# A change to a kernel

A Trainium2 kernel in raw Bass. Each change is traced through the code before it is run; then its result is given, and at the end why.

## The inputs

The reference program's inputs, by name, type and shape:

~~~text
L0_attn_a_hidden_states: float32 [2, 1024, 256]
L0_attn_a_Wq: float32 [256, 256]
L0_attn_a_bq: float32 [256]
L0_attn_a_Wk: float32 [256, 256]
L0_attn_a_bk: float32 [256]
L0_attn_a_Wv: float32 [256, 256]
L0_attn_a_bv: float32 [256]
L0_attn_a_Wo: float32 [256, 256]
L0_attn_a_bo: float32 [256]
L0_attn_b_wq: float32 [256, 256]
L0_attn_b_wk: float32 [256, 64]
L0_attn_b_wv: float32 [256, 64]
L0_attn_b_wo: float32 [256, 256]
L0_ffn_w_gate: float32 [256, 1024]
L0_ffn_w_up: float32 [256, 1024]
L0_ffn_w_down: float32 [1024, 256]
~~~

## The kernel

This version passes the check below. Parts that the changes do not touch are left out, as marked.

~~~python
from contextlib import ExitStack
import concourse.bass as bass
from concourse import mybir
F32 = mybir.dt.float32
BF16 = mybir.dt.bfloat16
ALU = mybir.AluOpType
ACT = mybir.ActivationFunctionType
AX = mybir.AxisListType
P = 128
BATCH, SEQ, D = 2, 1024, 256
TOKENS = BATCH * SEQ
TILES = TOKENS // P
BT = SEQ // P
DK = D // P
HEADS, HD = 32, 8
# ... lines 16 to 20 left out
INNER = 1024
BANK = 512
HALF = SEQ // BANK
GH = 4
GPB = HEADS // GH
GROUPS = BATCH * GPB
PARTS = 3
Q_PART = (0, 0, 1, 1, 0, 2)
K_PART = (0, 1, 0, 1, 2, 0)
ROWS = HD * len(Q_PART)
MROW = ROWS + 8
PAR = 64
UNITS = HALF * BT
# ... lines 34 to 39 stand in the diff
    return [(kind, kt + kind - qh * (BANK // P)) for kind in (0, 1)
            if kt + kind < BT and (kt + kind) // (BANK // P) == qh]
MASKED_UNITS = [u for u in range(UNITS) if masked_blocks(u)]
MPG = len(MASKED_UNITS)
def hybrid_kernel(nc, x_in, wq_a, bq_a, wk_a, bk_a, wv_a, bv_a, wo_a, bo_a,
                  wq_b, wk_b, wv_b, wo_b, w_gate, w_up, w_down, out):
    ctx = ExitStack()
    with ctx:
        def sb(name, shape, dt=F32):
            return ctx.enter_context(nc.sbuf_tensor(name, shape, dt))
        def sem(name):
            return ctx.enter_context(nc.semaphore(name))
# ... lines 52 to 58 left out
        ctx_rows = [dram(f"ctx_rows{a}", (GROUPS, GH, VW, SEQ), F32) for a in range(2)]
        inv_rows = [dram(f"inv_rows{a}", (BATCH, HEADS, SEQ), F32) for a in range(2)]
# ... lines 61 to 86 left out
        mres2 = sb("mres2", [P, HALF, CPH])
        nought = sb("nought", [P, HALF, CPH])
        mparts = sb("mparts", [P, HALF, 2, PARTS, CPH // 2], BF16)
# ... lines 90 to 131 stand in the diff
        x_loaded = [sem(f"x_loaded{b}") for b in range(BATCH)]
# ... lines 133 to 139 stand in the diff
        mrow_loaded = sem("mrow_loaded")
        ctx_stored = sem("ctx_stored")
        sums_loaded = sem("sums_loaded")
        inv_stored = sem("inv_stored")
        ctx_loaded = [sem(f"ctx_loaded{i}") for i in range(2)]
        out_stored = sem("out_stored")
        const_ready = sem("const_ready")
        area_set = sem("area_set")
        ln_stats, ln_mv, ln_sd, ln_rstd, ln_xn = (sem(s) for s in ("ln_stats", "ln_mv", "ln_sd", "ln_rstd", "ln_xn"))
        ln_tr, ln_evac = sem("ln_tr"), sem("ln_evac")
        proj_ready, hi_done, rest_done, mid_done, lo_done = (
            sem(s) for s in ("proj_ready", "hi_done", "rest_done", "mid_done", "lo_done"))
        v_ready, v_done = sem("v_ready"), sem("v_done")
        vaug_ready = sem("vaug_ready")
        max_ready, max_used = sem("max_ready"), sem("max_used")
        cols_ready, split_done, mparts_ready = sem("cols_ready"), sem("split_done"), sem("mparts_ready")
        mT_ready, mT_copied = sem("mT_ready"), sem("mT_copied")
        st_ready, exp_done, masked, pv_done, ctx_copied = (
# ... lines 158 to 164 stand in the diff
        QUARTERS = [
            [(0, 0, P), (0, 1, P), (1, 0, P), (1, 1, P)],
            [(0, 0, P), (0, 1, P), (1, 0, KV_HEADS * HD)],
        ]
        PCH = [2 * len(q) for q in QUARTERS]
        PBASE = [0, BATCH * PCH[0]]
        VCH = [BT // 2, 1]
        VBASE = [0, BATCH * VCH[0]]
        SD = 16 * len(Q_PART)
        NQ = [len(q) for q in QUARTERS]
# ... lines 175 to 180 stand in the diff
        @block.sync
        def _(sp):
            for b in range(BATCH):
# ... lines 184 to 198 left out
            def store_stacks(a, b):
                for j, (w, m, rows) in enumerate(QUARTERS[a]):
                    n = QBASE[a] + b * NQ[a] + j
                    sp.wait_ge(lo_done, PBASE[a] + b * PCH[a] + 2 * j + 2)
                    for blk, part in enumerate((Q_PART, K_PART)[w]):
                        if a == 1 and w == 1:
                            dst = k_stacks_b[b * GPB:(b + 1) * GPB, blk * HD:(blk + 1) * HD, :]
                        else:
# ... lines 207 to 213 stand in the diff
                    qs = (q_stacks, q_stacks_b)[a]
                    sp.dma_start(q[lo:lo + ROWS, buf, par::2, :],
# ... lines 216 to 225 left out
            def load_st_stack(a, g, buf):
                if not isinstance(g, int) or g >= 2 or a:
                    sp.wait_ge(st_ready, GH * UNITS * (GROUPS * a + g - 1))
                load_stack(a, g, buf, q_st, k_st, st_loaded[buf])
# ... lines 230 to 245 left out
            def group(a, g, buf, first=False, ahead=2):
                if ahead >= 2:
                    load_max_stack(a, g + 2, buf)
                if ahead >= 1:
                    load_st_stack(a, g + 1, 1 - buf)
                if not first:
                    store_ctx(a, g - 1, 1)
                move_max(a, g, buf, 1)
# ... lines 254 to 304 stand in the diff
            sp.wait_ge(out_stored, 16 * (TILES // 2))
        @block.tensor
        def _(pe):
            def norm_transpose(k, b):
                n = 2 * k + b
                for tp in range(BT // 2):
                    pe.wait_ge(ln_xn, BT * n + 2 * tp + 2)
                    if 4 * n + tp >= 2:
                        pe.wait_ge(ln_evac, 4 * n + tp - 1)
                    for t in range(2):
                        for d in range(DK):
                            mm = pe.transpose(psum[:, 6 + tp % 2, (t * DK + d) * P:(t * DK + d + 1) * P],
                                              xn[:, 2 * tp + t, d * P:(d + 1) * P], ident[:])
                    mm.then_inc(ln_tr, 1)
# ... lines 319 to 324 stand in the diff
                        if n >= 4:
                            pe.wait_ge(rest_done, n - 3)
                        for k in range(DK):
                            mm = pe.matmul(psum[0:rows, n % 4, :], w_a[a][w][:, k, m * P:m * P + rows],
# ... lines 329 to 333 left out
                for v in range(VCH[a]):
                    n = VBASE[a] + b * VCH[a] + v
                    if n >= 2:
                        pe.wait_ge(v_done, n - 1)
                    for t in range(per):
                        tok = b * SEQ + (v * per + t) * P
                        for k in range(DK):
# ... lines 341 to 347 stand in the diff
                if c == 0:
# ... lines 349 to 356 left out
                else:
                    pieces, at = [], 0
                    while at < SEQ:
                        key = ((tile - 1) * P + at) % SEQ
# ... lines 361 to 370 stand in the diff
                if not isinstance(g, int) or n >= 1:
# ... lines 372 to 402 left out
            def group(a, g, buf, first=False, ahead=True):
                for u in range(UNITS):
# ... lines 405 to 408 left out
                    scores(a, g, buf, u, 0)
# ... lines 410 to 437 stand in the diff
                    for w, base, done in ((wg, 0, gate_ready), (wu, 2, up_ready)):
                        if n >= 2:
                            pe.wait_ge(hid_done, n - 1)
                        for k in range(DK):
                            mm = pe.matmul(psum[:, base + r % 2, :], w[:, k, cols],
                                           xnT[:, k, c * BANK:(c + 1) * BANK], start=(k == 0), stop=(k == DK - 1))
                        mm.then_inc(done, 1)
            def down(f, c):
# ... lines 446 to 464 stand in the diff
                    max_scores(a, 0, 0, c)
# ... lines 466 to 468 left out
                with pe.Fori(0, (GROUPS - 2) // 2) as i:
                    group(a, 2 * i + 1, 1)
# ... lines 471 to 489 stand in the diff
                n = 2 * k + b
                act.wait_ge(ln_mv, n + 1)
                if n == 0:
                    act.wait_ge(const_ready, 1)
                act.activation(std[:], mv[:, :, 1], ACT.Sqrt, bias=eps[:]).then_inc(ln_sd, 1)
            def copy_transposed(k, b):
                n = 2 * k + b
                for tp in range(BT // 2):
                    act.wait_ge(ln_tr, 4 * n + tp + 1)
# ... lines 499 to 514 stand in the diff
                            act.activation(dst, psum[0:rows, n % 4, :], ACT.Identity,
                                           bias=bqk[:, w, m:m + 1]).then_inc(hi_done, 1)
# ... lines 517 to 526 stand in the diff
            def exps(a, g, u):
                G = GROUPS * a + g
                if not isinstance(g, int) or UNITS * G + u >= PRING:
                    act.wait_ge(pv_done, UNITS * G + u - PRING + 1)
# ... lines 531 to 534 left out
            def copy_ctx(a, g, qh):
# ... lines 536 to 539 left out
                act.copy(ctx_sb[:, qh, :], psum[:, PV_BANK, :]).then_inc(ctx_copied, 1)
            def group(a, g, first=False):
                for u in range(UNITS):
                    exps(a, g, u)
                    if u == 0 and not first:
# ... lines 545 to 590 stand in the diff
                    ins = dve.bn_stats(stats[:, t, :], x[:, b * BT + t, :])
                ins.then_inc(ln_stats, 1)
# ... lines 593 to 604 left out
            def copy_v(a, b):
                for v in range(VCH[a]):
                    n = VBASE[a] + b * VCH[a] + v
                    dve.wait_ge(v_ready, n + 1)
                    bank = psum[:, 4 + n % 2, :]
                    if a == 0:
                        dve.tensor_tensor(
                            vsb[:, b * GPB:(b + 1) * GPB, 2 * v:2 * v + 2, :].rearrange("p g k c -> p k g c"),
                            bank.rearrange("p (k g c) -> p k g c", k=2, g=GPB),
                            bv_rows[:].rearrange("p (o g c) -> p o g c", o=1, g=GPB).to_broadcast((P, 2, GPB, GH * HD)),
                            ALU.add).then_inc(v_done, 1)
                    else:
# ... lines 617 to 632 stand in the diff
                            dve.wait_ge(lo_done, n - 1)
                        if a == 0:
                            dve.scalar_tensor_tensor(out=resid[0:rows, n % 2, :], in0=psum[0:rows, n % 4, :],
                                                     scalar=bqk[:, w, m:m + 1], in1=hi, op0=ALU.add,
                                                     op1=ALU.subtract).then_inc(rest_done, 1)
                        else:
# ... lines 639 to 653 stand in the diff
                G = GROUPS * a + g
                col = (head % 2) * (CPH // 2) + (head // 2) * (BT // HALF) + qt
                if r == 0 and (not isinstance(g, int) or G >= 1):
                    dve.wait_ge(mparts_ready, HALF * (G - 1) + qh + 1)
                dve.wait_ge(max_ready, CHUNKS * G + c + 1)
# ... lines 659 to 678 left out
            def group(a, g, ahead=True):
                for u in range(UNITS):
                    if ahead:
                        maxima(a, g + 1, 2 * u)
                        maxima(a, g + 1, 2 * u + 1)
                    if u == 3:
# ... lines 685 to 764 stand in the diff
            pool.wait_ge(area_set, 1)
            pool.affine_select(out=ident[:], in_=ident[:], compare_op=ALU.not_equal, fill=1.0, base=0,
                               pattern=[[-1, P]], channel_multiplier=1).then_inc(split_done, 1)
            pool.wait_ge(split_done, 1)
# ... lines 769 to 785 stand in the diff
                else:
                    src = src.rearrange("p k (h d) -> p k h d", h=1).to_broadcast((P, BT, GH, HD))
                pool.tensor_copy(vaug[:, buf, :, :, 0:HD], src).then_inc(vaug_ready, 1)
# ... lines 789 to 821 left out
            def group(a, g, buf, ahead=True):
                for u in range(UNITS):
                    if a == 1 and u in MASKED_UNITS:
                        mask_probs(a, g, u)
                    if u == 1:
                        split_max(a, g, 1)
                    if u == 4 and ahead:
                        extend_v(a, g + 1, 1 - buf)
                    if u == 9 and ahead:
                        split_max(a, g + 1, 0)
# ... lines 832 to 835 left out
            pool.wait_ge(area_set, 3)
            pool.affine_select(out=band[:], in_=band[:], compare_op=ALU.is_gt, fill=0.0, base=WINDOW,
                               pattern=[[0, 2], [-1, 2 * P]], channel_multiplier=1).then_inc(area_set, 1)
            pool.wait_ge(area_set, 4)
            pool.memset(band[:, 0, 0:P], 0.0)
# ... lines 841 to 853 stand in the diff
                with pool.Fori(0, (GROUPS - 2) // 2) as i:
                    group(a, 2 * i + 1, 1)
# ... lines 856 to 872 left out
    for i, (shape, dtype) in enumerate(_OUTS):
# ... lines 874 to 878 left out
~~~

## The check

Each version is built for the chip and then run in the instruction-level simulator with its race detector on. The run must end, and the outputs must be finite and agree with the reference within bounds. A version can fail by a data race, a semaphore race, a deadlock, NaN or inf, wrong values, a read of memory that it has not written, or a refusal by the build. The simulator fills memory that was never written with NaN and refuses most reads of bytes that still belong to an earlier tile.

## Change 1, to the kernel above

~~~diff
--- before.py
+++ after.py
@@ -34,6 +34,8 @@
 CHUNKS = GH * BT
 CPH = CHUNKS // HALF
 PRING = 4
+AREA = 23552
+TWO_ONES = 1.0019378662109375
 VW = 32
 def masked_blocks(unit):
     qh, kt = divmod(unit, BT)
@@ -90,42 +92,44 @@
         mT = sb("mT", [CPH * PARTS, HALF, P], BF16)
         sums = sb("sums", [P, BATCH, 2 * P])
         isums = sb("isums", [P, BATCH, 2 * P])
-        area = sb("area", [P, 24576])
-        top = [0]
-        def carve(n_bytes, shape, dt):
-            size = 4 if dt == F32 else 2
+        area = sb("area", [P, AREA])
+        def carve(at, shape, dt):
             n = 1
-            for s in shape:
-                n *= s
-            a = top[0]
-            top[0] += n * size // 4
-            v = area[:, a:top[0]]
+            for size in shape:
+                n *= size
+            end = at + n * (4 if dt == F32 else 2) // 4
+            assert end <= AREA, end
+            v = area[:, at:end]
             if dt != F32:
                 v = v.bitcast(dt)
             names = "abcd"[:len(shape)]
             return v.rearrange("p (" + " ".join(names) + ") -> p " + " ".join(names),
-                               **{names[i]: shape[i] for i in range(len(shape))})
-        q_max, q_st = (carve(0, [2, GH, SEQ], BF16) for _ in range(2))
-        k_max, k_st = (carve(0, [2, GH // 2, SEQ], BF16) for _ in range(2))
-        vaug = carve(0, [2, BT, GH, VW], F32)
-        probs = carve(0, [PRING, GH, BANK], F32)
-        ctx_sb = carve(0, [HALF, BANK], F32)
-        parts = ctx_top = None
-        attention_top = top[0]
-        top[0] = attention_top - HALF * BANK - PRING * GH * BANK
-        parts = carve(0, [2, PARTS, SEQ], BF16)
-        resid = carve(0, [2, BANK], F32)
-        top[0] = attention_top - HALF * BANK - PRING * GH * BANK
-        ctxn = carve(0, [2, DK, BANK], F32)
-        inv = carve(0, [2, DK, BANK], F32)
-        top[0] = 0
-        hid = carve(0, [2, INNER // P, BANK], F32)
-        gated = carve(0, [2, BANK], F32)
-        mag = carve(0, [4, BANK], F32)
-        wins = carve(0, [6, BANK], BF16)
-        tally = carve(0, [4, BANK], BF16)
-        tally2 = carve(0, [4, BANK], BF16)
-        assert top[0] <= 24576 and attention_top <= 24576, (top[0], attention_top)
+                               **dict(zip(names, shape))), end
+        probs, at = carve(0, [PRING, GH, BANK], F32)
+        ctx_sb, at = carve(at, [HALF, BANK], F32)
+        ones_at = at
+        k_max, at = carve(at, [2, GH // 2, SEQ], BF16)
+        k_st, at = carve(at, [2, GH // 2, SEQ], BF16)
+        vaug_at = at
+        vaug, at = carve(at, [2, BT, GH, VW], F32)
+        q_st_at = at
+        q_st, at = carve(at, [2, GH, SEQ], BF16)
+        q_max_at = at
+        q_max, at = carve(at, [2, GH, SEQ], BF16)
+        q_max_end = at
+        hid, at = carve(0, [2, INNER // P, BANK], F32)
+        gated, at = carve(at, [2, BANK], F32)
+        mag, at = carve(at, [4, BANK], F32)
+        wins, at = carve(at, [6, BANK], BF16)
+        tally, at = carve(at, [4, BANK], BF16)
+        tally2, at = carve(at, [4, BANK], BF16)
+        assert at <= q_st_at
+        parts, at = carve(q_st_at, [2, PARTS, SEQ], BF16)
+        resid, at = carve(at, [2, BANK], F32)
+        assert at <= q_max_at
+        ctxn, at = carve(q_max_at, [2, DK, BANK], F32)
+        inv, at = carve(at, [2, DK, BANK], F32)
+        assert at <= q_max_end
         psum = ctx.enter_context(nc.psum_tensor("psum", [P, 8, BANK], F32))
         T_BANK = psum[:, 7, :].bitcast(BF16)
         PV_BANK = 6
@@ -133,7 +137,7 @@
         w_loaded = [sem("wa_loaded"), sem("wb_loaded")]
         wf_loaded = sem("wf_loaded")
         bias_loaded = sem("bias_loaded")
-        stacks_stored = sem("stacks_stored")
+        stacks_stored = [sem(f"stacks_stored{i}") for i in range(2)]
         max_loaded = [sem(f"max_stack_loaded{i}") for i in range(2)]
         st_loaded = [sem(f"stack_loaded{i}") for i in range(2)]
         mrow_stored = sem("mrow_stored")
@@ -158,7 +162,7 @@
             sem(s) for s in ("st_ready", "exp_done", "masked", "pv_done", "ctx_copied"))
         isums_ready, ctxn_ready, o_ready = sem("isums_ready"), sem("ctxn_ready"), sem("o_ready")
         turn_started, mask_started = sem("turn_started"), sem("mask_started")
-        x_biased, x_updated = sem("x_biased"), sem("x_updated")
+        x_biased, x_attended, x_fed = sem("x_biased"), sem("x_attended"), sem("x_fed")
         gate_ready, up_ready, silu_done, hid_done, mag_done, wins_done, tally_done, tally2_done, sparse_done, down_ready = (
             sem(s) for s in ("gate_ready", "up_ready", "silu_done", "hid_done", "mag_done", "wins_done",
                              "tally_done", "tally2_done", "sparse_done", "down_ready"))
@@ -175,6 +179,8 @@
         QBASE = [0, BATCH * NQ[0]]
         w_a = [[wqkvo[0], wqkvo[1], wqkvo[2], wqkvo[3]], [wqo_b[0], wkv_b[0], wkv_b[1], wqo_b[1]]]
         STACK_DMAS = 64
+        def stored(slot, pairs):
+            return SD * ((pairs + 1 - slot) // 2)
         def loads(G, buf):
             return STACK_DMAS // 2 * (G - buf) + STACK_DMAS
         block = ctx.enter_context(nc.Block())
@@ -207,7 +213,7 @@
                             stacks = ((q_stacks, k_stacks), (q_stacks_b, None))[a][w]
                             g0 = b * GPB + m * (P // HD // GH)
                             dst = stacks[g0:g0 + P // HD // GH, :, blk * HD:(blk + 1) * HD, :]
-                        sp.dma_start(dst, parts[0:rows, n % 2, part, :]).then_inc(stacks_stored, 16)
+                        sp.dma_start(dst, parts[0:rows, n % 2, part, :]).then_inc(stacks_stored[n % 2], 16)
             def load_stack(a, g, buf, q, keys, done):
                 for par in range(2):
                     lo = PAR * par
@@ -254,51 +260,62 @@
                 store_ctx(a, g, 0)
                 if ahead >= 1:
                     move_max(a, g + 1, 1 - buf, 0)
+            def store_inverses(a, b):
+                sp.dma_start(sums[:, b, :],
+                             ctx_rows[a][b * GPB:(b + 1) * GPB, :, HD, :].rearrange(
+                                 "g i (s c) -> g i s c", c=2 * P)).then_inc(sums_loaded, 16)
+                sp.wait_ge(isums_ready, BATCH * a + b + 1)
+                sp.dma_start(inv_rows[a][b].rearrange("h (s c) -> h s c", c=2 * P),
+                             isums[:, b, :]).then_inc(inv_stored, 16)
+                sp.wait_ge(inv_stored, 16 * (BATCH * a + b + 1))
+            def load_ctx(a, b):
+                for c in (HALF * b, HALF * b + 1):
+                    qh = c % HALF
+                    if c >= 2:
+                        sp.wait_ge(o_ready, 8 * a + 2 * (c - 1))
+                    for m in range(DK):
+                        g0 = b * GPB + m * (GPB // DK)
+                        hs = HEADS // DK
+                        sp.dma_start(ctxn[:, c % 2, m, :],
+                                     ctx_rows[a][g0:g0 + GPB // DK, :, 0:HD, qh * BANK:(qh + 1) * BANK]
+                                     ).then_inc(ctx_loaded[c % 2], 16)
+                        sp.dma_start(inv[:, c % 2, m, :],
+                                     inv_rows[a][b, m * hs:(m + 1) * hs, qh * BANK:(qh + 1) * BANK].rearrange(
+                                         "h (o t) -> h o t", o=1).to_broadcast((hs, HD, BANK))
+                                     ).then_inc(ctx_loaded[c % 2], 16)
             for a in range(2):
                 store_stacks(a, 0)
-                sp.wait_ge(stacks_stored, SD * (QBASE[a] + NQ[a]))
-                sp.wait_ge(area_set, 5 + a)
+                for i in range(2):
+                    sp.wait_ge(stacks_stored[i], stored(i, QBASE[a] + NQ[a]))
+                sp.wait_ge(area_set, 5 + 2 * a)
                 load_max_stack(a, 0, 0)
-                load_st_stack(a, 0, 0)
                 load_max_stack(a, 1, 1)
                 store_stacks(a, 1)
-                sp.wait_ge(stacks_stored, SD * (QBASE[a] + BATCH * NQ[a]))
+                for i in range(2):
+                    sp.wait_ge(stacks_stored[i], stored(i, QBASE[a] + BATCH * NQ[a]))
+                sp.wait_ge(area_set, 6 + 2 * a)
+                load_st_stack(a, 0, 0)
                 move_max(a, 0, 0, 0)
                 group(a, 0, 0, first=True)
-                with sp.Fori(0, (GROUPS - 4) // 2) as i:
+                with sp.Fori(0, GPB // 2) as i:
+                    group(a, 2 * i + 1, 1)
+                    group(a, 2 * i + 2, 0)
+                sp.wait_ge(ctx_stored, 16 * (HALF * (GROUPS * a + GPB) + 1))
+                store_inverses(a, 0)
+                with sp.Fori(GPB // 2, (GROUPS - 4) // 2) as i:
                     group(a, 2 * i + 1, 1)
                     group(a, 2 * i + 2, 0)
                 group(a, GROUPS - 3, 1)
                 group(a, GROUPS - 2, 0, ahead=1)
+                sp.wait_ge(max_ready, CHUNKS * GROUPS * (a + 1))
+                load_ctx(a, 0)
                 group(a, GROUPS - 1, 1, ahead=0)
                 store_ctx(a, GROUPS - 1, 1)
                 sp.wait_ge(ctx_stored, 16 * HALF * GROUPS * (a + 1))
-                for b in range(BATCH):
-                    sp.dma_start(sums[:, b, :],
-                                 ctx_rows[a][b * GPB:(b + 1) * GPB, :, HD, :].rearrange(
-                                     "g i (s c) -> g i s c", c=2 * P)).then_inc(sums_loaded, 16)
-                for b in range(BATCH):
-                    sp.wait_ge(isums_ready, BATCH * a + b + 1)
-                    sp.dma_start(inv_rows[a][b].rearrange("h (s c) -> h s c", c=2 * P),
-                                 isums[:, b, :]).then_inc(inv_stored, 16)
-                for c in range(BATCH * HALF):
-                    b, qh = divmod(c, HALF)
-                    if c == 0:
-                        sp.wait_ge(inv_stored, 16 * BATCH * (a + 1))
-                    if c >= 2:
-                        sp.wait_ge(o_ready, 8 * a + 2 * (c - 1))
-                    for m in range(DK):
-                        g0 = b * GPB + m * (GPB // DK)
-                        sp.dma_start(ctxn[:, c % 2, m, :],
-                                     ctx_rows[a][g0:g0 + GPB // DK, :, 0:HD, qh * BANK:(qh + 1) * BANK]
-                                     ).then_inc(ctx_loaded[c % 2], 16)
-                        hs = HEADS // DK
-                        sp.dma_start(inv[:, c % 2, m, :],
-                                     inv_rows[a][b, m * hs:(m + 1) * hs, qh * BANK:(qh + 1) * BANK].rearrange(
-                                         "h (o t) -> h o t", o=1).to_broadcast((hs, HD, BANK))
-                                     ).then_inc(ctx_loaded[c % 2], 16)
+                store_inverses(a, 1)
+                load_ctx(a, 1)
             for c in range(TILES // 2):
-                sp.wait_ge(x_updated, 8 * 3 + c + 1)
+                sp.wait_ge(x_fed, 8 + c + 1)
                 b, t = divmod(2 * c, BT)
                 sp.dma_start(out[b, t * P:(t + 2) * P, :].rearrange("(t p) d -> p t d", p=P),
                              x[:, 2 * c:2 * c + 2, :]).then_inc(out_stored, 16)
@@ -319,6 +336,8 @@
             def project(a, b):
                 pe.wait_ge(w_loaded[a], 64)
                 pe.wait_ge(ln_evac, 4 * (4 * a + b) + 4)
+                if a == 1:
+                    pe.wait_ge(hid_done, 8 * (3, 4)[b])
                 for j, (w, m, rows) in enumerate(QUARTERS[a]):
                     for half in range(HALF):
                         n = PBASE[a] + b * PCH[a] + 2 * j + half
@@ -341,7 +360,7 @@
                             mm = pe.matmul(psum[:, 4 + n % 2, t * width:(t + 1) * width], xnT[:, k, tok:tok + P],
                                            w_a[a][2][:, k, :], start=(k == 0), stop=(k == DK - 1))
                     mm.then_inc(v_ready, 1)
-            def max_scores(a, g, buf, c):
+            def max_scores(a, g, buf, c, split=False):
                 qh, r = divmod(c, CPH)
                 head, qt = divmod(r, BT // HALF)
                 tile, n = qh * (BT // HALF) + qt, CHUNKS * (GROUPS * a + g) + c
@@ -361,10 +380,17 @@
                         size = min(BANK - at % BANK, SEQ - key)
                         pieces.append((at, key, size))
                         at += size
-                for at, key, size in pieces:
-                    mm = pe.matmul(slot[:, at:at + size], q, keys[:, key:key + size], start=True, stop=True,
-                                   skip_group_check=True)
-                mm.then_inc(max_ready, 1)
+                def multiply(some):
+                    for at, key, size in some:
+                        mm = pe.matmul(slot[:, at:at + size], q, keys[:, key:key + size], start=True, stop=True,
+                                       skip_group_check=True)
+                    return mm
+                def rest():
+                    multiply([p for p in pieces if p[0] >= BANK]).then_inc(max_ready, 1)
+                multiply([p for p in pieces if p[0] < BANK])
+                if split:
+                    return rest
+                rest()
             def turn_max(a, g, qh):
                 n = HALF * (GROUPS * a + g) + qh
                 pe.wait_ge(mparts_ready, n + 1)
@@ -410,28 +436,34 @@
                     scores(a, g, buf, u, 1)
                     if ahead:
                         max_scores(a, g + 1, 1 - buf, 2 * u)
+                        second = max_scores(a, g + 1, 1 - buf, 2 * u + 1, split=True)
                     scores(a, g, buf, u, 2)
                     if ahead:
-                        max_scores(a, g + 1, 1 - buf, 2 * u + 1)
+                        second()
                     scores(a, g, buf, u, 3)
                     if u:
                         times_v(a, g, buf, u - 1)
                     elif not first:
                         times_v(a, g - 1, 1 - buf, UNITS - 1)
-            def project_out(a):
-                for c in range(BATCH * HALF):
+            def project_out(a, b):
+                if b == 0:
+                    pe.wait_ge(ctx_copied, HALF * GROUPS * (a + 1))
+                for c in (HALF * b, HALF * b + 1):
                     pe.wait_ge(ctxn_ready, 4 * a + c + 1)
                     for pair in range(2):
-                        n = 8 * a + 2 * c + pair
-                        if n % 8 >= 2:
-                            pe.wait_ge(x_updated, 16 * a + n % 8 - 1)
+                        n = 2 * (c % HALF) + pair
+                        if n >= 2:
+                            pe.wait_ge(x_attended, 8 * a + 4 * b + n - 1)
                         for t in range(2):
                             tok = (2 * pair + t) * P
                             for m in range(DK):
-                                mm = pe.matmul(psum[:, pair, t * D:(t + 1) * D], ctxn[:, c % 2, m, tok:tok + P],
+                                mm = pe.matmul(psum[:, 6 + pair, t * D:(t + 1) * D], ctxn[:, c % 2, m, tok:tok + P],
                                                w_a[a][3][:, m, :], start=(m == 0), stop=(m == DK - 1))
                         mm.then_inc(o_ready, 1)
             def gate_up(f, c, h):
+                pe.wait_ge(ln_evac, 4 * (2 * (2 * f + 1) + c // HALF) + 4)
+                if f == 0 and c == 3 and h == 0:
+                    pe.wait_ge(rest_done, PBASE[1] + PCH[1])
                 for r in range(4):
                     n = 32 * f + 8 * c + 4 * h + r
                     cols = slice(h * 4 * P + r, (h + 1) * 4 * P, 4)
@@ -446,19 +478,16 @@
                 pe.wait_ge(sparse_done, 8 * f + 2 * c + 2)
                 for pair in range(2):
                     if c:
-                        pe.wait_ge(x_updated, 8 * (2 * f + 1) + 2 * (c - 1) + pair + 1)
+                        pe.wait_ge(x_fed, 8 * f + 2 * (c - 1) + pair + 1)
+                    if f == 0 and c == 2:
+                        pe.wait_ge(v_done, VBASE[1] + VCH[1])
                     for t in range(2):
                         tok = (2 * pair + t) * P
                         for i in range(INNER // P):
                             mm = pe.matmul(psum[:, 4 + pair, t * D:(t + 1) * D], hid[:, c % 2, i, tok:tok + P],
                                            wd[:, i, :], start=(i == 0), stop=(i == INNER // P - 1))
                     mm.then_inc(down_ready, 1)
-            pe.wait_ge(const_ready, 1)
-            for a in range(2):
-                for b in range(BATCH):
-                    norm_transpose(2 * a, b)
-                for b in range(BATCH):
-                    project(a, b)
+            def attend(a):
                 pe.wait_ge(rest_done, PBASE[a] + BATCH * PCH[a])
                 pe.wait_ge(v_done, VBASE[a] + BATCH * VCH[a])
                 for c in range(CHUNKS):
@@ -471,19 +500,37 @@
                     group(a, 2 * i + 2, 0)
                 group(a, GROUPS - 1, 1, ahead=False)
                 times_v(a, GROUPS - 1, 1, UNITS - 1)
-                project_out(a)
-                for b in range(BATCH):
-                    norm_transpose(2 * a + 1, b)
+            pe.wait_ge(const_ready, 1)
+            for b in range(BATCH):
+                norm_transpose(0, b)
+            for b in range(BATCH):
+                project(0, b)
+            for a in range(2):
+                attend(a)
+                project_out(a, 0)
+                norm_transpose(2 * a + 1, 0)
                 if a == 0:
                     pe.wait_ge(wf_loaded, 48)
-                for c in range(TOKENS // BANK):
-                    if c % HALF == 0:
-                        pe.wait_ge(ln_evac, 4 * (2 * (2 * a + 1) + c // HALF) + 4)
-                    gate_up(a, c, 0)
-                    if c:
-                        down(a, c - 1)
-                    gate_up(a, c, 1)
-                down(a, TOKENS // BANK - 1)
+                gate_up(a, 0, 0)
+                gate_up(a, 0, 1)
+                project_out(a, 1)
+                gate_up(a, 1, 0)
+                down(a, 0)
+                norm_transpose(2 * a + 1, 1)
+                gate_up(a, 1, 1)
+                gate_up(a, 2, 0)
+                down(a, 1)
+                gate_up(a, 2, 1)
+                if a == 0:
+                    norm_transpose(2, 0)
+                    project(1, 0)
+                gate_up(a, 3, 0)
+                down(a, 2)
+                gate_up(a, 3, 1)
+                down(a, 3)
+                if a == 0:
+                    norm_transpose(2, 1)
+                    project(1, 1)
         @block.scalar
         def _(act):
             def norm(k, b):
@@ -499,16 +546,14 @@
                     act.copy(xnT[:, :, (b * BT + 2 * tp) * P:(b * BT + 2 * tp + 2) * P].rearrange(
                         "p d (t c) -> p d t c", t=2),
                         psum[:, 6 + tp % 2, :].rearrange("p (t d c) -> p d t c", t=2, d=DK)).then_inc(ln_evac, 1)
-            def split(a):
-                total = BATCH * PCH[a]
-                for i in range(total + 1):
-                    if i < total:
-                        b, r = divmod(i, PCH[a])
-                        j, half = divmod(r, HALF)
+            def split(a, b):
+                for i in range(PCH[a] + 1):
+                    if i < PCH[a]:
+                        j, half = divmod(i, HALF)
                         w, m, rows = QUARTERS[a][j]
-                        n, s = PBASE[a] + i, QBASE[a] + b * NQ[a] + j
+                        n, s = PBASE[a] + b * PCH[a] + i, QBASE[a] + b * NQ[a] + j
                         if s >= 2 and half == 0:
-                            act.wait_ge(stacks_stored, SD * (s - 1))
+                            act.wait_ge(stacks_stored[s % 2], stored(s % 2, s - 1))
                         act.wait_ge(proj_ready, n + 1)
                         dst = parts[0:rows, s % 2, 0, half * BANK:(half + 1) * BANK]
                         if a == 0:
@@ -517,10 +562,9 @@
                         else:
                             act.copy(dst, psum[0:rows, n % 4, :]).then_inc(hi_done, 1)
                     if i:
-                        b, r = divmod(i - 1, PCH[a])
-                        j, half = divmod(r, HALF)
+                        j, half = divmod(i - 1, HALF)
                         w, m, rows = QUARTERS[a][j]
-                        n, s = PBASE[a] + i - 1, QBASE[a] + b * NQ[a] + j
+                        n, s = PBASE[a] + b * PCH[a] + i - 1, QBASE[a] + b * NQ[a] + j
                         act.wait_ge(rest_done, n + 1)
                         act.copy(parts[0:rows, s % 2, 1, half * BANK:(half + 1) * BANK],
                                  resid[0:rows, n % 2, :]).then_inc(mid_done, 1)
@@ -545,46 +589,65 @@
                         copy_ctx(a, g - 1, 1)
                     if u == BT:
                         copy_ctx(a, g, 0)
-            def feed_forward(f):
-                for c in range(TOKENS // BANK):
-                    for h in range(2):
-                        for r in range(5):
-                            n = 32 * f + 8 * c + 4 * h + r
-                            if r < 4:
-                                act.wait_ge(gate_ready, n + 1)
-                                if n >= 2:
-                                    act.wait_ge(hid_done, n - 1)
-                                act.activation(gated[:, r % 2, :], psum[:, r % 2, :], ACT.Silu).then_inc(silu_done, 1)
-                            if r:
-                                act.wait_ge(hid_done, n)
-                                if r == 1 and 8 * f + 2 * c + h:
-                                    act.wait_ge(wins_done, 3 * (8 * f + 2 * c + h))
-                                act.activation(mag[:, r - 1, :], hid[:, c % 2, 4 * h + r - 1, :],
-                                               ACT.Abs).then_inc(mag_done, 1)
-            act.wait_ge(bias_loaded, 64)
-            for a in range(2):
-                for b in range(BATCH):
-                    norm(2 * a, b)
-                    copy_transposed(2 * a, b)
-                split(a)
+            def silu_and_size(f, c, h):
+                for r in range(5):
+                    n = 32 * f + 8 * c + 4 * h + r
+                    if r < 4:
+                        act.wait_ge(gate_ready, n + 1)
+                        if n >= 2:
+                            act.wait_ge(hid_done, n - 1)
+                        act.activation(gated[:, r % 2, :], psum[:, r % 2, :], ACT.Silu).then_inc(silu_done, 1)
+                    if r:
+                        act.wait_ge(hid_done, n)
+                        if r == 1 and 8 * f + 2 * c + h:
+                            act.wait_ge(wins_done, 3 * (8 * f + 2 * c + h))
+                        act.activation(mag[:, r - 1, :], hid[:, c % 2, 4 * h + r - 1, :],
+                                       ACT.Abs).then_inc(mag_done, 1)
+            def attend(a):
                 group(a, 0, first=True)
                 with act.Fori(0, (GROUPS - 2) // 2) as i:
                     group(a, 2 * i + 1)
                     group(a, 2 * i + 2)
                 group(a, GROUPS - 1)
                 copy_ctx(a, GROUPS - 1, 1)
-                for b in range(BATCH):
-                    norm(2 * a + 1, b)
-                    copy_transposed(2 * a + 1, b)
-                feed_forward(a)
+            act.wait_ge(bias_loaded, 64)
+            for b in range(BATCH):
+                norm(0, b)
+                copy_transposed(0, b)
+            for b in range(BATCH):
+                split(0, b)
+            for a in range(2):
+                attend(a)
+                norm(2 * a + 1, 0)
+                copy_transposed(2 * a + 1, 0)
+                silu_and_size(a, 0, 0)
+                silu_and_size(a, 0, 1)
+                silu_and_size(a, 1, 0)
+                norm(2 * a + 1, 1)
+                copy_transposed(2 * a + 1, 1)
+                silu_and_size(a, 1, 1)
+                silu_and_size(a, 2, 0)
+                silu_and_size(a, 2, 1)
+                if a == 0:
+                    norm(2, 0)
+                    copy_transposed(2, 0)
+                    split(1, 0)
+                silu_and_size(a, 3, 0)
+                silu_and_size(a, 3, 1)
+                if a == 0:
+                    norm(2, 1)
+                    copy_transposed(2, 1)
+                    split(1, 1)
         @block.vector
         def _(dve):
             def norm(k, b):
                 n = 2 * k + b
                 if k == 0:
                     dve.wait_ge(x_loaded[b], 16)
+                elif k % 2:
+                    dve.wait_ge(x_attended, 8 * (k // 2) + 4 * (b + 1))
                 else:
-                    dve.wait_ge(x_updated, 8 * (k - 1) + 4 * (b + 1))
+                    dve.wait_ge(x_fed, 4 * (b + 1))
                 if n:
                     dve.wait_ge(ln_xn, BT * n)
                 for t in range(BT):
@@ -617,16 +680,12 @@
                         dve.tensor_copy(
                             vsb[:, b * GPB:(b + 1) * GPB, :, 0:HD].rearrange("p g k c -> p k g c"),
                             bank.rearrange("p (k g c) -> p k g c", k=BT, g=GPB)).then_inc(v_done, 1)
-            def split(a):
-                total = BATCH * PCH[a]
-                for i in range(total + 1):
-                    if i and i % PCH[a] == 0:
-                        copy_v(a, i // PCH[a] - 1)
-                    if i < total:
-                        b, r = divmod(i, PCH[a])
-                        j, half = divmod(r, HALF)
+            def split(a, b):
+                for i in range(PCH[a] + 1):
+                    if i < PCH[a]:
+                        j, half = divmod(i, HALF)
                         w, m, rows = QUARTERS[a][j]
-                        n, s = PBASE[a] + i, QBASE[a] + b * NQ[a] + j
+                        n, s = PBASE[a] + b * PCH[a] + i, QBASE[a] + b * NQ[a] + j
                         dve.wait_ge(hi_done, n + 1)
                         hi = parts[0:rows, s % 2, 0, half * BANK:(half + 1) * BANK]
                         if n >= 2:
@@ -639,15 +698,15 @@
                             dve.tensor_tensor(resid[0:rows, n % 2, :], psum[0:rows, n % 4, :], hi,
                                               ALU.subtract).then_inc(rest_done, 1)
                     if i:
-                        b, r = divmod(i - 1, PCH[a])
-                        j, half = divmod(r, HALF)
+                        j, half = divmod(i - 1, HALF)
                         w, m, rows = QUARTERS[a][j]
-                        n, s = PBASE[a] + i - 1, QBASE[a] + b * NQ[a] + j
+                        n, s = PBASE[a] + b * PCH[a] + i - 1, QBASE[a] + b * NQ[a] + j
                         dve.wait_ge(mid_done, n + 1)
                         dve.tensor_tensor(parts[0:rows, s % 2, 2, half * BANK:(half + 1) * BANK],
                                           resid[0:rows, n % 2, :],
                                           parts[0:rows, s % 2, 1, half * BANK:(half + 1) * BANK],
                                           ALU.subtract).then_inc(lo_done, 1)
+                copy_v(a, b)
             def maxima(a, g, c):
                 qh, r = divmod(c, CPH)
                 head, qt = divmod(r, BT // HALF)
@@ -685,80 +744,105 @@
                         copy_turned(a, g, 1)
                     if u == 11 and ahead:
                         copy_turned(a, g + 1, 0)
-            def project_out(a):
-                for b in range(BATCH):
-                    dve.wait_ge(sums_loaded, 16 * BATCH * (a + 1))
-                    dve.reciprocal(isums[:, b, :], sums[:, b, :]).then_inc(isums_ready, 1)
-                if a == 0:
-                    dve.wait_ge(x_biased, 1)
-                for c in range(BATCH * HALF):
-                    dve.wait_ge(ctx_loaded[c % 2], 64 * (2 * a + c // 2 + 1))
-                    dve.tensor_tensor(ctxn[:, c % 2], ctxn[:, c % 2], inv[:, c % 2], ALU.mult).then_inc(ctxn_ready, 1)
-                    for pair in range(2):
-                        n = 2 * c + pair
-                        dve.wait_ge(o_ready, 8 * a + n + 1)
-                        xs = x[:, 2 * n:2 * n + 2, :].rearrange("p t d -> p (t d)")
-                        dve.tensor_tensor(xs, psum[:, pair, :], xs, ALU.add).then_inc(x_updated, 1)
-            def feed_forward(f):
-                for c in range(TOKENS // BANK):
-                    for h in range(2):
-                        n0 = 8 * f + 2 * c + h
-                        if c >= 2 and h == 0:
-                            dve.wait_ge(down_ready, 8 * f + 2 * (c - 1))
-                        for r in range(4):
-                            n = 4 * n0 + r
-                            dve.wait_ge(up_ready, n + 1)
-                            dve.wait_ge(silu_done, n + 1)
-                            dve.tensor_tensor(hid[:, c % 2, 4 * h + r, :], psum[:, 2 + r % 2, :], gated[:, r % 2, :],
-                                              ALU.mult).then_inc(hid_done, 1)
-                        if h == 0 and c:
-                            add_down(f, c - 1)
-                        dve.wait_ge(mag_done, 4 * (n0 + 1))
-                        if n0:
-                            dve.wait_ge(tally2_done, 4 * n0)
-                        for lo, w0, w1 in ((0, 0, 3), (1, 3, 5), (2, 5, 6)):
-                            k = w1 - w0
-                            dve.tensor_tensor(wins[:, w0:w1, :], mag[:, lo:lo + 1, :].to_broadcast((P, k, BANK)),
-                                              mag[:, lo + 1:4, :], ALU.is_ge).then_inc(wins_done, 1)
-                        dve.wait_ge(wins_done, 3 * (n0 + 1))
-                        if n0:
-                            dve.wait_ge(sparse_done, n0)
-                        for r, (i, j, op) in enumerate(((0, 1, ALU.add), (3, 4, ALU.add), (5, 1, ALU.subtract),
-                                                        (2, 4, ALU.add))):
-                            dve.tensor_tensor(tally[:, r, :], wins[:, i, :], wins[:, j, :], op).then_inc(tally_done, 1)
-                        for r, (i, op) in enumerate(((2, ALU.add), (0, ALU.subtract), (3, ALU.subtract), (5, ALU.add))):
-                            dve.wait_ge(tally_done, 4 * n0 + r + 1)
-                            dve.tensor_tensor(tally2[:, r, :], tally[:, r, :], wins[:, i, :], op).then_inc(tally2_done, 1)
-                        for r, (need, op) in enumerate(((2.0, ALU.is_ge), (1.0, ALU.is_ge), (0.0, ALU.is_ge),
-                                                        (1.0, ALU.is_le))):
-                            dve.wait_ge(tally2_done, 4 * n0 + r + 1)
-                            ins = dve.scalar_tensor_tensor(out=hid[:, c % 2, 4 * h + r, :], in0=tally2[:, r, :], scalar=need,
-                                                           in1=hid[:, c % 2, 4 * h + r, :], op0=op, op1=ALU.mult)
-                        ins.then_inc(sparse_done, 1)
-                add_down(f, TOKENS // BANK - 1)
+            def invert_sums(a, b):
+                dve.wait_ge(sums_loaded, 16 * (BATCH * a + b + 1))
+                dve.reciprocal(isums[:, b, :], sums[:, b, :]).then_inc(isums_ready, 1)
+            def divide_ctx(a, c):
+                dve.wait_ge(ctx_loaded[c % 2], 64 * (2 * a + c // 2 + 1))
+                dve.tensor_tensor(ctxn[:, c % 2], ctxn[:, c % 2], inv[:, c % 2], ALU.mult).then_inc(ctxn_ready, 1)
+            def add_attention(a, c):
+                for pair in range(2):
+                    n = 2 * c + pair
+                    dve.wait_ge(o_ready, 8 * a + n + 1)
+                    xs = x[:, 2 * n:2 * n + 2, :].rearrange("p t d -> p (t d)")
+                    dve.tensor_tensor(xs, psum[:, 6 + pair, :], xs, ALU.add).then_inc(x_attended, 1)
+            def hidden(f, c, h):
+                n0 = 8 * f + 2 * c + h
+                if c >= 2 and h == 0:
+                    dve.wait_ge(down_ready, 8 * f + 2 * (c - 1))
+                for r in range(4):
+                    n = 4 * n0 + r
+                    dve.wait_ge(up_ready, n + 1)
+                    dve.wait_ge(silu_done, n + 1)
+                    dve.tensor_tensor(hid[:, c % 2, 4 * h + r, :], psum[:, 2 + r % 2, :], gated[:, r % 2, :],
+                                      ALU.mult).then_inc(hid_done, 1)
+                if h == 0 and c:
+                    add_down(f, c - 1)
+                dve.wait_ge(mag_done, 4 * (n0 + 1))
+                if n0:
+                    dve.wait_ge(tally2_done, 4 * n0)
+                for lo, w0, w1 in ((0, 0, 3), (1, 3, 5), (2, 5, 6)):
+                    k = w1 - w0
+                    dve.tensor_tensor(wins[:, w0:w1, :], mag[:, lo:lo + 1, :].to_broadcast((P, k, BANK)),
+                                      mag[:, lo + 1:4, :], ALU.is_ge).then_inc(wins_done, 1)
+                dve.wait_ge(wins_done, 3 * (n0 + 1))
+                if n0:
+                    dve.wait_ge(sparse_done, n0)
+                for r, (i, j, op) in enumerate(((0, 1, ALU.add), (3, 4, ALU.add), (5, 1, ALU.subtract),
+                                                (2, 4, ALU.add))):
+                    dve.tensor_tensor(tally[:, r, :], wins[:, i, :], wins[:, j, :], op).then_inc(tally_done, 1)
+                for r, (i, op) in enumerate(((2, ALU.add), (0, ALU.subtract), (3, ALU.subtract), (5, ALU.add))):
+                    dve.wait_ge(tally_done, 4 * n0 + r + 1)
+                    dve.tensor_tensor(tally2[:, r, :], tally[:, r, :], wins[:, i, :], op).then_inc(tally2_done, 1)
+                for r, (need, op) in enumerate(((2.0, ALU.is_ge), (1.0, ALU.is_ge), (0.0, ALU.is_ge),
+                                                (1.0, ALU.is_le))):
+                    dve.wait_ge(tally2_done, 4 * n0 + r + 1)
+                    ins = dve.scalar_tensor_tensor(out=hid[:, c % 2, 4 * h + r, :], in0=tally2[:, r, :], scalar=need,
+                                                   in1=hid[:, c % 2, 4 * h + r, :], op0=op, op1=ALU.mult)
+                ins.then_inc(sparse_done, 1)
             def add_down(f, c):
                 for pair in range(2):
                     dve.wait_ge(down_ready, 8 * f + 2 * c + pair + 1)
                     xs = x[:, 4 * c + 2 * pair:4 * c + 2 * pair + 2, :].rearrange("p t d -> p (t d)")
-                    dve.tensor_tensor(xs, psum[:, 4 + pair, :], xs, ALU.add).then_inc(x_updated, 1)
-            dve.wait_ge(bias_loaded, 64)
-            for a in range(2):
-                for b in range(BATCH):
-                    norm(2 * a, b)
-                split(a)
+                    dve.tensor_tensor(xs, psum[:, 4 + pair, :], xs, ALU.add).then_inc(x_fed, 1)
+            def attend(a):
                 for c in range(CHUNKS):
                     maxima(a, 0, c)
                     if c == CPH + 7:
                         copy_turned(a, 0, 0)
                 group(a, 0)
-                with dve.Fori(0, (GROUPS - 2) // 2) as i:
+                with dve.Fori(0, GPB // 2) as i:
+                    group(a, 2 * i + 1)
+                    group(a, 2 * i + 2)
+                invert_sums(a, 0)
+                with dve.Fori(GPB // 2, (GROUPS - 2) // 2) as i:
                     group(a, 2 * i + 1)
                     group(a, 2 * i + 2)
                 group(a, GROUPS - 1, ahead=False)
-                project_out(a)
-                for b in range(BATCH):
-                    norm(2 * a + 1, b)
-                feed_forward(a)
+                divide_ctx(a, 0)
+                divide_ctx(a, 1)
+            dve.wait_ge(bias_loaded, 64)
+            for b in range(BATCH):
+                norm(0, b)
+            for b in range(BATCH):
+                split(0, b)
+            for a in range(2):
+                attend(a)
+                if a == 0:
+                    dve.wait_ge(x_biased, 1)
+                add_attention(a, 0)
+                add_attention(a, 1)
+                norm(2 * a + 1, 0)
+                invert_sums(a, 1)
+                hidden(a, 0, 0)
+                hidden(a, 0, 1)
+                for c in (2, 3):
+                    divide_ctx(a, c)
+                    add_attention(a, c)
+                hidden(a, 1, 0)
+                norm(2 * a + 1, 1)
+                hidden(a, 1, 1)
+                hidden(a, 2, 0)
+                hidden(a, 2, 1)
+                if a == 0:
+                    norm(2, 0)
+                    split(1, 0)
+                hidden(a, 3, 0)
+                hidden(a, 3, 1)
+                add_down(a, 3)
+                if a == 0:
+                    norm(2, 1)
+                    split(1, 1)
         @block.gpsimd
         def _(pool):
             pool.memset(ident[:], 0.0).then_inc(area_set, 1)
@@ -769,17 +853,20 @@
             pool.tensor_copy(ident_bf[:], ident[:])
             pool.memset(nought[:], 0.0)
             pool.memset(eps[:], EPS).then_inc(const_ready, 1)
-            def set_area():
-                for t, value in ((q_max, 0.0), (q_st, 0.0), (k_max, 1.0), (k_st, 1.0)):
-                    pool.memset(t, value)
-                pool.memset(vaug[:].rearrange("p a b c d -> p (a b c d)"), 1.0).then_inc(area_set, 1)
+            def set_area(first):
+                if first:
+                    pool.memset(area[:, q_max_at:q_max_end], 0.0)
+                    pool.memset(area[:, ones_at:vaug_at], TWO_ONES)
+                    pool.memset(area[:, vaug_at:q_st_at], 1.0).then_inc(area_set, 1)
+                else:
+                    pool.memset(area[:, q_st_at:q_max_at], 0.0).then_inc(area_set, 1)
             def extend_v(a, g, buf):
                 G = GROUPS * a + g
                 if not isinstance(g, int) or g >= 2:
                     pool.wait_ge(pv_done, UNITS * (G - 1))
                 if isinstance(g, int) and g == 0:
                     pool.wait_ge(v_done, VBASE[a] + BATCH * VCH[a])
-                pool.wait_ge(area_set, 5 + a)
+                pool.wait_ge(area_set, 5 + 2 * a)
                 src = vsb[:, g, :, 0:(GH * HD, HD)[a]]
                 if a == 0:
                     src = src.rearrange("p k (h d) -> p k h d", d=HD)
@@ -841,13 +928,16 @@
             for a in range(2):
                 if a == 1:
                     pool.wait_ge(down_ready, 8)
-                set_area()
+                set_area(first=True)
                 if a == 0:
                     pool.wait_ge(bias_loaded, 64)
                     pool.wait_ge(ln_xn, BATCH * BT)
                     pool.tensor_tensor(x[:], x[:], bo_rows[:].rearrange("p (o d) -> p o d", o=1).to_broadcast(
                         (P, TILES, D)), ALU.add).then_inc(x_biased, 1)
-                pool.wait_ge(area_set, 5 + a)
+                for i in range(2):
+                    pool.wait_ge(stacks_stored[i], stored(i, QBASE[a] + BATCH * NQ[a]))
+                set_area(first=False)
+                pool.wait_ge(area_set, 5 + 2 * a)
                 extend_v(a, 0, 0)
                 split_max(a, 0, 0)
                 group(a, 0, 0)
~~~

### Trace

1. The hunks in order.
 - Constants: `AREA = 23552`, `TWO_ONES`.
 - `carve` now takes an explicit offset. Every attention buffer in `area` moves, and so do `parts`, `resid`, `ctxn` and `inv`.
 - `stacks_stored` becomes two semaphores, and `stored` supplies their targets.
 - `x_updated` becomes `x_attended` and `x_fed`.
 - Sync: early `store_inverses(a, 0)`, early `load_ctx(a, 0)`, and `area_set` targets 5..8.
 - Tensor: split `max_scores`; `project_out` per batch on banks 6 and 7; feed-forward interleaved with `project_out`, `norm_transpose` and `project(1, b)`.
 - Scalar and vector: matching reorders, with `split` per batch.
 - Pool: `set_area` in two parts.

2. Layout, in fp32 words: probs 0–8192, ctx_sb 8192–9216, k_max –11264, k_st –13312, vaug –15360, q_st –19456, q_max –23552. Overlays: hid 0–8192, gated 8192–9216, mag –11264, wins –12800, tally –13824, tally2 –14848; parts 15360–18432, resid –19456; ctxn 19456–21504, inv –23552. All asserts hold, and the area is smaller than before. The new pair to note is gated exactly over ctx_sb: gated[0] over ctx_sb[0], gated[1] over ctx_sb[1].

3. Does `TWO_ONES` give two bf16 ones? The pattern 0x3F803F80 is 1 + 16256/8388608 = 1.00193786621…, which matches the constant.

4. Are the `stacks_stored` counts right? SD = 96, six DMAs per pair. For 4 pairs, `stored` gives 192 on each slot. For pairs = 11, slot 0 has 6 and slot 1 has 5. In `split`, s=2 waits for `stored(0, 1)` = 96, which is pair 0, and s=3 waits for `stored(1, 2)` = 96, which is pair 1. Each slot has one pair in flight at a time, so a full target cannot be met by another pair's increments.

5. Does `area_set` line up? Four increments precede `set_area`, by the waits `area_set, 3` and `area_set, 4`. Then come 5 and 6 for a=0, and 7 and 8 for a=1. Sync waits for 5+2a before the max stack and 6+2a before the st stack. The q_st memset follows all of `stacks_stored`, which follows `lo_done`, the last use of parts and resid. For a=1, the first memsets follow `down_ready, 8`, and `down(0, 3)` waits for `sparse_done` 8, so mag, wins and the tallies are dead by then.

6. Could the mid-loop `store_inverses(a, 0)` block? After groups 0..8, stores (0,0)..(8,0) are issued: 8·2+1 = 17 stores, the target of `16 * (HALF * (GROUPS * a + GPB) + 1)`. The vector engine runs groups 1..8, then `invert_sums(a, 0)`. Everything that group 8 needs from sync in the printed lines is issued before the wait. No cycle appears. Sync's second loop covers groups 9..12, then 13, 14 and 15 follow explicitly.

7. Does `load_ctx(a, 0)` overwrite a live q_max? It follows `max_ready, CHUNKS * GROUPS * (a + 1)`, after every max matmul. What `move_max` writes is left out; its name and the MROW size do not settle it, and nothing printed puts it in q_max.

8. Banks 6 and 7 under `project_out(a, 0)`: the wait on `ctx_copied` covers bank 6. `ctxn_ready` comes from the vector engine after its last `copy_turned`, which covers bank 7. `project_out(a, 1)` follows a `gate_up` that waited for `ln_evac`. `norm_transpose(2a+1, 1)` follows `ln_xn`, which follows `x_attended`.

9. Banks 0–3 and 4–5 under `project(1, 0)`: the wait for `hid_done` 24 frees banks 0–3, since gate n=0..23 is consumed. `gate_up(0, 3, 0)` waits for `rest_done`. The v banks follow `x_fed` 4 through `norm(2, 0)`, and `down(0, 2)` waits for `v_done`. Batch 1 waits for `hid_done` 32 and `x_fed` 8. These close.

10. Is ctx_sb dead when gated is first written? The writer is `act.activation(gated[:, r % 2, :], psum[:, r % 2, :], ACT.Silu)` in `silu_and_size(0, 0, 0)`. For n=0 and n=1 the only wait is `gate_ready, n + 1`; `hid_done` is waited for only when n >= 2. The other side is the store DMAs, which read ctx_sb and raise `ctx_stored`. The last two are (15, 0), inside `group(a, GROUPS - 1, 1, ahead=0)`, and (15, 1), from `store_ctx(a, GROUPS - 1, 1)`.

 Tracing `gate_ready` back: `gate_up(0, 0, 0)` needs `ln_evac` 12. That needs `norm_transpose(1, 0)`, which needs `ln_xn` from the vector `norm(1, 0)`, which needs `x_attended` 4. Those adds need `o_ready` from `project_out(0, 0)`, which needs `ctx_copied` 32 and `ctxn_ready` 1 and 2. `divide_ctx(0, 0)` and `(0, 1)` need `ctx_loaded`, raised by `load_ctx(0, 0)`. Sync issues `load_ctx(a, 0)` before `group(a, GROUPS - 1, …)`, so before both last stores are even issued.

 `ctx_copied` says that the scalar engine has written ctx_sb, not that the DMA has read it.

11. Can another wait close it? The full `ctx_stored` is waited for by sync at `16 * HALF * GROUPS * (a + 1)`, followed by `store_inverses(a, 1)` and `sums_loaded`. The vector engine meets that in `invert_sums(a, 1)`, which stands after `norm(2a+1, 0)`. So neither the transposes nor `gate_up(a, 0, 0)` r=0,1 needs it. `hidden` comes later, so only writes from n=2 onward inherit the order through `hid_done`.

 The scalar engine's `copy_ctx` has a part left out. A wait there comes before the copy being made; for (15, 1) it precedes the store of that same copy, so it cannot cover that store. Thus gated[1] at n=1 is unordered with the read of ctx_sb[:, 1, :] by the (15, 1) store. Whether (15, 0) is covered does not matter.

 The Trainium skill's DMA page says that the completion semaphore is the ordering available to an author, and no such wait stands on this path. For a=1, n=33 waits for `hid_done` 32, all from f=0, so the gap repeats.

12. The removed lines explain it: the old loop loaded every context only after `ctx_stored` for all groups, so the feed-forward inherited that order. The store will usually finish during the long norm, so values may come out right, but a detector looking for an order finds none.

13. Weighing: no build refusal, deadlock or count error was found. The split `max_scores` emits its pieces below BANK, then those at or above, with one increment at the end, and the scores matmuls between use other slots as far as printed. The unordered pair, Silu write to gated against the store's read of ctx_sb, holds on every schedule and is met at the first feed-forward. The forecast is a data race.

Verdict before the run: it fails with a data race (chance of passing: 9 in 100).

### Result

The version failed with a data race.

~~~text
RaceCondition: Single-core race (core 0)
WRITE(area) without proper synchronization with prior op READ(area) that updates ctx_stored to 496, but this WRITE only waited on ctx_stored >= 480. The prior op is SDMA packets on HWDGE queue of SP (qSPDynamicHW) engines 0,1,2,3,4,5,6,7,8,9,10,11,12,13,14,15 (#329 on engine 0).
Prior Instruction I-565 :  SP DMACopy wait:S[ctx_copied]>=31 out=[dt.float32@ctx_rows0_set+1966080:[[1024, 128], [1, 512]]] in=[dt.float32@area_set+8192:[[23552, 128], [1, 512]]] queue=qSPDynamicHW mode=Copy oob_is_err=True cce_op=AluOpType.bypass single_packet=False ant_dge_precooked=True  update:S[ctx_stored]+=16
Current Instruction I-7083 : ACT Activation wait:S[gate_ready]>=1 out=[dt.float32@area_set+8192:[[23552, 128], [1, 512]]] in=[dt.float32@psum_set:[[4096, 128], [1, 512]], 0, 1, 0] func=ActivationFunctionType.Silu  update:S[silu_done]++1
~~~

## Trying a fix

Steps 10 and 11 found this fault: I-7083 is the Silu write of gated[0] at word 8192, I-565 the (15, 0) store that reads ctx_sb[0] and brings `ctx_stored` to 496. Only 480 was waited for. One scalar wait for 512, or 1024 when f is 1, before the first Silu covers both gated halves.

~~~diff
--- before.py
+++ after.py
@@ -595,4 +595,6 @@
                     if r < 4:
                         act.wait_ge(gate_ready, n + 1)
+                        if n == 32 * f:
+                            act.wait_ge(ctx_stored, 16 * HALF * GROUPS * (f + 1))
                         if n >= 2:
                             act.wait_ge(hid_done, n - 1)
~~~

The wait counts all 32 stores of each attention, so both reads of ctx_sb precede either gated write. It cannot close a cycle: the last stores need only `ctx_copied`, raised earlier by the same engine, and `load_ctx(a, 0)` ahead of them waits for no feed-forward result. Later `ctx_stored` increments follow this wait through new scalar copies. The other printed overlays appear ordered; the remaining risk is a hidden fault in left-out lines, such as `move_max`. Chance of passing: 86 in 100.

The patched version passed the check.

The pass confirms that the fault is gone in the simulator; the patched version was not run on a chip. The patch cures it in both attentions and gives up only the overlap of the first two Silu writes with the last stores. "The last stores need only `ctx_copied`" is too narrow: sync must first pass its `max_ready` wait and `move_max`, whose lines are left out. The pass shows no deadlock.

## Why change 1 failed

The rule is that an instruction that overwrites a buffer must be ordered after every DMA that reads the old contents; by the Trainium skill's DMA page, what an author has for this is the DMA's completion semaphore. `ctx_copied` tells only that the buffer was filled.

In the kernel before the change, `gated` lay over `k_max` and `ctx_sb` stood apart at words 22528 to 23552. Sync also waited for all of `ctx_stored` before any context load. With both protections gone, a chip may store Silu values as context; no chip run shows how often.

The trace in hindsight. Steps 10 and 11 decided it. Step 11 proved the second pair, n=1 against (15, 1), and set the first aside: "Whether (15, 0) is covered does not matter". The run reported that first pair and showed it uncovered; no run reported the (15, 1) pair, and the patched version's wait orders both.

Step 12 is incomplete in "The removed lines explain it": the lost wait is half of the cause, and the new layout, which made the overlap, is the other half. "Will usually finish during the long norm" there is a guess. Step 5 is inexact where it calls `lo_done` "the last use of parts and resid": the store DMAs read `parts` after it, and the memset is safe because it waits for their `stacks_stored`. Steps 7, 11 and 13 left doubts on unprinted lines; the message settles step 11's about (15, 0), and the patched version's pass shows no failure in the simulator from the others.

To carry over. When a change moves overlays and also starts later work earlier, list for each new overlay the DMAs that may still read the old buffer, and find their completion semaphores on the path to the first instruction that overwrites what they read; a semaphore for the copy that filled the buffer does not count.
